# A change to a kernel

A Trainium2 kernel in raw Bass. Each change is traced through the code before it is run; then its result is given, and at the end why.

## The inputs

The reference program's inputs, by name, type and shape:

~~~text
x: float32 [8, 256, 128]
itok_B_0_7: int32 [8]
itok_B_0_3: int32 [8]
L0_cond_wi: float32 [512, 128]
L0_cond_wo: float32 [128, 512]
L0_cond_common_wi_a: float32 [16, 128]
L0_cond_common_wi_b: float32 [512, 16]
L0_cond_common_wo_a: float32 [16, 512]
L0_cond_common_wo_b: float32 [128, 16]
L0_cond_experts_wi_a: float32 [8, 16, 128]
L0_cond_experts_wi_b: float32 [8, 512, 16]
L0_cond_experts_wo_a: float32 [8, 16, 512]
L0_cond_experts_wo_b: float32 [8, 128, 16]
L0_ffn_Wg: float32 [4, 128, 4]
L0_ffn_bg: float32 [4, 4]
L0_ffn_W1: float32 [4, 128, 512]
L0_ffn_b1: float32 [4, 512]
L0_ffn_W2: float32 [4, 512, 128]
L0_ffn_b2: float32 [4, 128]
L1_cond_lora_A: float32 [4, 16, 128]
L1_cond_lora_B: float32 [4, 128, 16]
L1_cond_lang_embed: float32 [4, 128]
L1_ffn_w1_w: float32 [512, 128]
L1_ffn_w1_s: float32 [512]
L1_ffn_w2_w: float32 [512, 128]
L1_ffn_w2_s: float32 [512]
L1_ffn_h1_w: float32 [512, 512]
L1_ffn_h1_s: float32 [512]
L1_ffn_h2_w: float32 [512, 512]
L1_ffn_h2_s: float32 [512]
L1_ffn_w3_w: float32 [128, 512]
L1_ffn_w3_s: float32 [128]
~~~

## The kernel

This version passes the check below. Parts that the changes do not touch are left out, as marked.

~~~python
from contextlib import ExitStack
import concourse.bass as bass
from concourse import mybir
ACT = mybir.ActivationFunctionType
ALU = mybir.AluOpType
AX_X = mybir.AxisListType.X
F32 = mybir.dt.float32
F32R = mybir.dt.float32r
I32 = mybir.dt.int32
P = 128
BATCHES, SEQ, D = 8, 256, 128
TOKENS = BATCHES * SEQ
CHUNK = 512
CHUNKS = TOKENS // CHUNK
PER_CHUNK = CHUNK // SEQ
F = 512
FC = F // P
RANK = 16
LORA_EXPERTS, LANGS = 8, 4
COND_ALPHA = 2.0
EXPERTS, ROUNDS = 4, 4
# ... lines 22 to 32 stand in the diff
PREP = 3
PREP_AT = (2, 6, 10)
LATE = FFN_PIECES - PREP * (ROUNDS - 1)
MOE_PIECES = 2 * EXPERTS * F // F
V_B1, V_B2, V_S1, V_S2, V_H1, V_H2, V_S3, V_WG = 0, 16, 20, 24, 28, 32, 36, 37
V_N = V_WG + ROUNDS * EXPERTS
MERGES = 2 * BATCHES + 2
# ... lines 40 to 45 left out
GATE_OPS = 14
CONSTS = 5 + EXPERTS
GATE_HALF = 8
# ... lines 49 to 66 left out
def adaln_ffn(nc, x_t, batch_ids, cond_base, lora_all, lang_lora, lang_embed,
              moe_w, vecs, gate_bias, ffn_w, out_t):
    ctx = ExitStack()
    with ctx:
# ... lines 71 to 74 left out
        x0 = sb("x0", [P, CHUNKS, CHUNK], F32)
        cur = sb("cur", [P, CHUNKS, CHUNK], F32)
        xhi = sb("xhi", [P, CHUNKS, CHUNK], F32R)
        xlo = sb("xlo", [P, CHUNKS, CHUNK], F32R)
        moe_hi = sb("moe_hi", [P, 2, EXPERTS * F], F32R)
        moe_lo = sb("moe_lo", [P, 2, EXPERTS * F], F32R)
# ... lines 81 to 83 left out
        lang_lo = sb("lang_lo", [P, BATCHES, D], F32R)
        hid_hi = sb("hid_hi", [P, 2, FC, CHUNK], F32R)
        hid_lo = sb("hid_lo", [P, 2, FC, CHUNK], F32R)
        act_out = sb("act_out", [P, 2, 2, CHUNK], F32)
        cw_all = sb("cw_all", [P, 2, EXPERTS, CHUNK], F32)
        prod = sb("prod", [P, 2, CHUNK], F32)
        stage = sb("stage", [P, RING * F], F32)
# ... lines 91 to 97 left out
        wg = sb("wg", [P, ROUNDS, SQ], F32R)
        wg_now = sb("wg_now", [P, SQ], F32R)
        ids = sb("ids", [1, 2 * BATCHES], I32)
        blank = sb("blank", [P, P], F32)
        upper = sb("upper", [SQ, EXPERTS, EXPERTS], F32)
        need = sb("need", [SQ, EXPERTS], F32)
        turned = sb("turned", [SQ, BLOCKS, SQ], F32)
# ... lines 105 to 117 left out
        tanh_gap = sb("tanh_gap", [SQ, BLOCKS, EXPERTS], F32)
        cw_tok = sb("cw_tok", [SQ, BLOCKS, SQ], F32)
        cw_row = sb("cw_row", [SQ, CHUNK], F32)
# ... lines 121 to 134 stand in the diff
        moe_in = [sem(f"moe_in{i}") for i in range(4)]
        ffn_in = [sem(f"ffn_in{i}") for i in range(2)]
        const_done = sem("const_done")
        x0_hi, x0_split = sem("x0_hi"), sem("x0_split")
        merge_done = sem("merge_done")
        merge_free = sem("merge_free")
        mer_hi_done, mer_lo_done = sem("mer_hi_done"), sem("mer_lo_done")
        moe_hi_done, moe_lo_done = sem("moe_hi_done"), sem("moe_lo_done")
        cond_h_done = sem("cond_h_done")
        relu_hi, relu_lo = sem("relu_hi"), sem("relu_lo")
        cond_cur, cond_xhi = sem("cond_cur"), sem("cond_xhi")
# ... lines 146 to 148 left out
        y_done = sem("y_done")
# ... lines 150 to 152 left out
        xhi_done, xs_done = sem("xhi_done"), sem("xs_done")
        logit_done, gate_step, tanh_done = sem("logit_done"), sem("gate_step"), sem("tanh_done")
        wg_step, wg_done = sem("wg_step"), sem("wg_done")
# ... lines 156 to 160 left out
        evac_done = sem("evac_done")
# ... lines 162 to 164 left out
        low_done = [sem(f"low_done{i}") for i in range(2)]
        out_done = sem("out_done")
# ... lines 167 to 178 stand in the diff
            return (0, 2, 6, 4)[f] if c < CHUNKS - 1 else FC + 2 * (f % 2)
        def out_bank(c):
# ... lines 181 to 196 left out
        def raw_piece(rnd, i, last):
            if last:
                return ffn_raw[:, i, :]
            return ffn_raw[:, bass.ds(PREP * rnd + i, 1), :].rearrange("p i f -> p (i f)")
        def batch_cols(b):
            return slice(SEQ * (b % PER_CHUNK), SEQ * (b % PER_CHUNK) + SEQ)
# ... lines 203 to 221 stand in the diff
                e = sp.value_load(ids[0:1, BATCHES + b:BATCHES + b + 1], min_val=0, max_val=LANGS - 1)
                sp.dma_start(lang_f[b // 4][0:RANK, b % 4, :],
                             lang_lora[bass.ds(e, 1), :, :].rearrange("e r n -> (e r) n")).then_inc(lang_in, 16)
                sp.dma_start(emb[:, b:b + 1],
                             lang_embed[bass.ds(e, 1), :].rearrange("e d -> d e")).then_inc(lang_in, 16)
            def store_gate(slot, turned, read, stored):
                sp.wait_ge(cw_turned, turned)
                if read is not None:
                    sp.wait_ge(cw_ready[slot], read)
# ... lines 231 to 233 left out
                sp.wait_ge(cw_stored, stored)
            def broadcast_gate(slot):
                sp.dma_start(cw_all[:, slot, :, :].rearrange("p e t -> p (e t)"),
# ... lines 237 to 244 stand in the diff
                counts = [(sp.to_reg(2 * pair + slot + 1), sp.to_reg(32 * pair + 16 * slot + 16),
                           sp.to_reg(2 * EXPERTS * pair + EXPERTS * (slot - 1) + ADD0)) for slot in range(2)]
                for slot, (turned, stored, gated) in enumerate(counts):
                    store_gate(slot, turned, read, stored)
                    sp.wait_ge(add_done, gated)
# ... lines 250 to 258 left out
        def _(pool):
            pool.memset(blank[:], 0.0).then_inc(const_done, 1)
            pool.memset(wg_raw[:], 0.0).then_inc(const_done, 1)
            pool.memset(cw_tok[:], 0.0).then_inc(const_done, 1)
            pool.memset(upper[:], 1.0).then_inc(const_done, 1)
            for i in range(EXPERTS):
                pool.memset(need[:, i:i + 1], 2.0 - i).then_inc(const_done, 1)
# ... lines 266 to 292 stand in the diff
                    return
                pool.wait_ge(prod_done, n + 1)
                pool.wait_ge(add_done, ADD0 + n)
                if last and e == 0:
                    pool.tensor_tensor(cur[:, c, :], cur[:, c, :], x0[:, c, :], ALU.add).then_inc(res_done, 1)
                    pool.wait_ge(res_done, c + 1)
                pool.tensor_tensor(cur[:, c, :], cur[:, c, :], prod[:, s % 2, :], ALU.add).then_inc(add_done, 1)
# ... lines 300 to 308 stand in the diff
            pool.wait_ge(ffn_lo_done, LATE)
            pool.dma_start(ffn_raw[:, 0:LATE, :], ffn_w[:, RING:FFN_PIECES, :]).then_inc(ffn_in[1], 16)
# ... lines 311 to 315 left out
            for c in range(CHUNKS):
# ... lines 317 to 321 left out
                if c == 0:
                    pool.wait_ge(xhi_done, CHUNKS * ROUNDS)
                    pool.tensor_tensor(xlo[:, CHUNKS - 1, :], cur[:, CHUNKS - 1, :],
                                       xhi[:, CHUNKS - 1, :].bitcast(F32), ALU.subtract).then_inc(xs_done, 1)
        @block.tensor
        def _(pe):
            def product(out, w_hi, w_lo, r_hi, r_lo, start, stop):
                pe.matmul(out, w_hi, r_hi, start=start, stop=False)
                mm = pe.matmul(out, w_hi, r_lo, start=False, stop=stop and w_lo is None)
# ... lines 331 to 363 stand in the diff
                for f in range(FC):
                    w = slice(f * P, (f + 1) * P)
                    mm = product(bank[:, 2 * (b % 2) + f // 2, (f % 2) * SEQ:(f % 2 + 1) * SEQ],
                                 mer_hi[:, b % AHEAD, 0, w], mer_lo[:, b % AHEAD, 0, w],
                                 xhi[:, b // PER_CHUNK, cols], xlo[:, b // PER_CHUNK, cols], True, True)
# ... lines 369 to 390 stand in the diff
                    pe.wait_ge(xs_done, CHUNKS * rnd + c + 1)
                for f in pieces:
                    if s != 0 or not isinstance(rnd, int) or rnd:
# ... lines 394 to 397 left out
            def expert_out(n, s):
                e = s % EXPERTS
                pe.wait_ge(add_done, n + 1)
                for fc in range(FC):
                    if fc % 2 == 0:
                        pe.wait_ge(lo_done, 2 * n + fc // 2 + 1)
                    w = slice(e * F + fc * D, e * F + (fc + 1) * D)
                    mm = product(bank[:, 4 + s % 2, :], moe_hi[:, 1, w], moe_lo[:, 1, w],
                                 hid_hi[:, s % 2, fc, :], hid_lo[:, s % 2, fc, :], fc == 0, fc == FC - 1)
# ... lines 407 to 415 stand in the diff
                    pe.wait_ge(unit_done, FC * (c - 1) + LAST // 2 + 1)
                for j in range(PER_CHUNK):
                    b, t = PER_CHUNK * c + j, slice(j * SEQ, (j + 1) * SEQ)
                    mm = product(bank[:, project_bank(c), t], lang_hi[:, b, :], lang_lo[:, b, :], xhi[:, c, t], xlo[:, c, t],
                                 True, True)
                mm.then_inc(proj_done, 1)
            def round_steps(rnd, last):
                for s in range(STEPS):
                    n = STEPS * rnd + s
                    if s < STEPS - 1:
# ... lines 426 to 445 stand in the diff
                        pe.wait_ge(low_any_done, 1)
                        pe.reg_load(inexact, low_any[0:1, 0:1].bitcast(I32))
                    expert_out(n, s)
# ... lines 449 to 482 stand in the diff
                round_steps(rnd, False)
            round_steps(ROUNDS - 1, True)
            def gated(c, f, w_lo):
                at = gated_bank(c, f)
# ... lines 487 to 503 left out
            def contract(out, piece, w, t, w_lo):
                for i in range(FC):
# ... lines 506 to 509 left out
                    at, cols = piece(i, w)
                    mm = product(out, ffn_hi[:, at, cols], w_lo and ffn_lo[:, at, cols],
# ... lines 512 to 514 left out
            def wide(kind, c, o, w_lo):
                at = wide_at(kind, c)
# ... lines 517 to 526 left out
                first = 2 + FC * (kind - H1)
# ... lines 528 to 546 left out
                ffn(None)
            with pe.Else():
# ... lines 549 to 570 stand in the diff
                        act.wait_ge(lo_done, 2 * n + f // 2 - 1)
                    act.wait_ge(h_done, FC * n + f + 1)
                    act.activation(act_out[:, f // 2, f % 2, :], bank[:, f, :], ACT.Gelu_apprx_tanh,
                                   bias=vec[:, V_B1 + e * FC + f:V_B1 + e * FC + f + 1]).then_inc(g_done, 1)
                    if f % 2 == 1:
                        if f == 1:
                            act.wait_ge(y_done, Y_COND if first else n + Y_COND - 1)
# ... lines 578 to 583 stand in the diff
                    b, t = PER_CHUNK * c + j, slice(j * SEQ, (j + 1) * SEQ)
                    act.activation(xhi[:, c, t], bank[:, project_bank(c), t], ACT.Identity, bias=emb[:, b:b + 1])\
                       .then_inc(z_hi, 1)
# ... lines 587 to 604 stand in the diff
                        act.activation(weight_piece(ffn_hi, rnd, i), raw_piece(rnd, i, last), ACT.Copy)\
                           .then_inc(ffn_hi_done, 1)
            def relu_high(b):
                act.wait_ge(cond_h_done, b + 1)
                if b >= 2:
                    act.wait_ge(y_done, b - 1)
                act.activation(hid_hi[:, b % 2, 0:2, :], bank[:, 2 * (b % 2):2 * (b % 2) + 2, :], ACT.Relu)\
                   .then_inc(relu_hi, 1)
            def x0_high(c):
                act.wait_ge(x_in[c], 16)
# ... lines 615 to 650 stand in the diff
            with act.Fori(0, ROUNDS - 1) as rnd:
                round_steps(rnd, False)
            round_steps(ROUNDS - 1, True)
            def high(t, pr, done, count):
                if pr == 0 and t < 2:
                    act.wait_ge(y_done, Y_MOE - 1 + t)
# ... lines 657 to 660 left out
            for kind, c in FFN_STAGES:
# ... lines 662 to 684 left out
                elif kind < W3:
                    t, at, v = hidden_at(kind, c), wide_at(kind, c), V_H1 if kind == H1 else V_H2
                    for o in range(FC):
# ... lines 688 to 692 left out
                        if o >= 2 and (kind, c) == LAST_STAGE:
                            act.wait_ge(gelu_done, FC * at + o + 1)
                            act.activation(l1_hi(t)[:, o, :], unsplit(t)[:, o, :], ACT.Copy).then_inc(hi_done, 1)
# ... lines 696 to 698 left out
        def _(dve):
            def x0_low(c):
# ... lines 701 to 729 stand in the diff
                                  .to_broadcast([SQ, BLOCKS, EXPERTS]), ALU.add).then_inc(gate_step, 1)
                dve.wait_ge(gate_step, at + 2)
                dve.tensor_tensor(logit[:], turned[:, :, 0:EXPERTS], logit_lo[:], ALU.add).then_inc(gate_step, 1)
                dve.wait_ge(gate_step, at + 3)
                dve.tensor_tensor(beats[:], logit[:].unsqueeze(3).to_broadcast(shape),
                                  logit[:].unsqueeze(2).to_broadcast(shape), ALU.is_ge).then_inc(gate_step, 1)
                dve.tensor_reduce(top[:], logit[:], AX_X, ALU.max).then_inc(gate_step, 1)
                dve.wait_ge(gate_step, at + 4)
                dve.tensor_tensor(beats_up[:].rearrange("p t i j -> p t (i j)"),
                                  beats[:].rearrange("p t i j -> p t (i j)"),
                                  upper[:].rearrange("p i j -> p (i j)").unsqueeze(1)
                                  .to_broadcast([SQ, BLOCKS, EXPERTS * EXPERTS]), ALU.mult).then_inc(gate_step, 1)
                dve.wait_ge(gate_step, at + 5)
                dve.tensor_tensor(below[:], logit[:], top[:].unsqueeze(2).to_broadcast([SQ, BLOCKS, EXPERTS]),
                                  ALU.subtract).then_inc(gate_step, 1)
                dve.wait_ge(gate_step, at + 6)
                dve.tensor_tensor(net[:], beats_up[:], beats_up[:].rearrange("p t i j -> p t j i"),
                                  ALU.subtract).then_inc(gate_step, 1)
            def gate_choice(q):
                at = GATE_OPS * q + GATE_HALF
                dve.wait_ge(gate_step, at)
                dve.tensor_reduce(wins[:], net[:], AX_X, ALU.add).then_inc(gate_step, 1)
                dve.wait_ge(gate_step, at + 1)
                dve.tensor_tensor(chosen[:], wins[:], need[:].unsqueeze(1).to_broadcast([SQ, BLOCKS, EXPERTS]),
                                  ALU.is_ge).then_inc(gate_step, 1)
                dve.wait_ge(gate_step, at + 2)
                dve.tensor_tensor(below_ch[:], below[:], chosen[:], ALU.mult).then_inc(gate_step, 1)
                dve.tensor_scalar(half_chosen[:], chosen[:], 0.5, None, ALU.mult).then_inc(gate_step, 1)
                dve.wait_ge(gate_step, at + 3)
                dve.tensor_reduce(second[:], below_ch[:], AX_X, ALU.add).then_inc(gate_step, 1)
                dve.wait_ge(gate_step, at + 5)
                dve.scalar_tensor_tensor(half_gap[:], second[:].unsqueeze(2).to_broadcast([SQ, BLOCKS, EXPERTS]),
                                         -0.5, below[:], ALU.mult, ALU.add).then_inc(gate_step, 1)
            def gate_weights(q, first=False):
                dve.wait_ge(tanh_done, q + 1)
                dve.scalar_tensor_tensor(cw_tok[:, :, 0:EXPERTS], tanh_gap[:], 1.0, half_chosen[:],
                                         ALU.add, ALU.mult).then_inc(cw_done, 1)
                dve.wait_ge(cw_done, q + 1)
                if not first:
                    dve.wait_ge(cw_stored, 16 * q)
                dve.transpose(cw_row[:], cw_tok[:].rearrange("p t r -> p (t r)")).then_inc(cw_turned, 1)
# ... lines 771 to 776 left out
            def mixture_sum(rnd, s):
# ... lines 778 to 784 left out
                if e == EXPERTS - 1:
                    dve.wait_ge(prod_done, n + 1)
                    dve.wait_ge(add_done, ADD0 + n)
                    dve.tensor_tensor(cur[:, c, :], cur[:, c, :], prod[:, s % 2, :], ALU.add).then_inc(add_done, 1)
# ... lines 789 to 819 stand in the diff
                        dve.wait_ge(low_max_done, FFN_PIECES)
# ... lines 821 to 845 left out
            def split_gate():
# ... lines 847 to 853 left out
                dve.tensor_tensor(wg[:, :, EXPERTS:2 * EXPERTS], wg_raw[:, :, 0:EXPERTS],
                                  wg[:, :, 0:EXPERTS].bitcast(F32), ALU.subtract).then_inc(wg_step, 1)
                dve.wait_ge(wg_step, 3)
                dve.tensor_copy(wg_now[:], wg[:, 0, :]).then_inc(wg_done, 1)
            def relu_low(b):
                dve.wait_ge(relu_hi, b + 1)
# ... lines 860 to 897 stand in the diff
            def stage_low(t, pr):
# ... lines 899 to 976 left out
~~~

## The check

Each version is built for the chip and then run in the instruction-level simulator with its race detector on. The run must end, and the outputs must be finite and agree with the reference within bounds. A version can fail by a data race, a semaphore race, a deadlock, NaN or inf, wrong values, a read of memory that it has not written, or a refusal by the build. The simulator fills memory that was never written with NaN and refuses most reads of bytes that still belong to an earlier tile. The race detector takes semaphore waits and drains, with what follows from them, as order. Queue order serves between TensorE's matmuls and transposes, except in the row-tile case below; on another engine it does not order a compute instruction's write after an earlier compute instruction's read, whatever the distance. It also counts as data races, when nothing orders them, two engines on one PSUM bank and 32-partition quadrant, reads included; two matmuls from different row tiles of one tiling mode into one bank and quadrant; and two Pool instructions in which different Q7 cores both read or both write the same 16 partitions, the cores being counted from each operand's start partition. A wait on an engine's compute instruction covers its earlier compute instructions. Most reads of SBUF or PSUM bytes last written under another tensor's name are refused, padding included.

## Change 1, to the kernel above

~~~diff
--- before.py
+++ after.py
@@ -22,11 +22,12 @@
 STEPS = CHUNKS * EXPERTS
 SQ = 32
 BLOCKS = CHUNK // SQ
-EARLY = 6
 AHEAD = 4
 LORA_W = D + F + F + D
-LOAD_AFTER = [0, 1, 3, 4]
-MOE_AT = {0: [0], 1: [1], 2: [2], 3: [3], 5: [4, 5], 6: [6, 7]}
+LOAD_AFTER = {3: 1, 5: 2, 7: 3}
+PAIRS = BATCHES // 2
+FIRST_MERGES = 6
+SCRATCH = 6
 FFN_PIECES = 3 + 2 * FC
 WARM, KEEP_WARM = 12, 2
 RING = 9
@@ -121,14 +122,15 @@
         cw_dram = nc.dram_tensor("cw_dram", [2, EXPERTS * CHUNK], F32).ap()
         base = cur[:, CHUNKS - 2:CHUNKS, :]
         lora = stage[:, 0:2 * LORA_W].rearrange("p (h n) -> p h n", h=2)
-        lang_f = [at.rearrange("p h (b n) -> p (h b) n", n=2 * D) for at in (act_out[:, 0, :, :], prod[:])]
+        lang_f = [stage[:, 2 * LORA_W + i * 8 * D:2 * LORA_W + (i + 1) * 8 * D].rearrange("p (b n) -> p b n", n=2 * D)
+                  for i in range(2)]
         mer_hi = ffn_hi[:, 0:2 * AHEAD, :].rearrange("p (b m) f -> p b m f", m=2)
         mer_lo = ffn_lo[:, 0:2 * AHEAD, :].rearrange("p (b m) f -> p b m f", m=2)
         moe_raw = cw_all[:].rearrange("p s e t -> p s (e t)")
         silu = stage[:, 0:FC * CHUNK].rearrange("p (f t) -> p f t", t=CHUNK)
         ffn_raw = stage[:].rearrange("p (i f) -> p i f", f=F)
         bank = ctx.enter_context(nc.psum_tensor("bank", [P, 8, CHUNK], F32))
-        MERGE, GATE, LAST = 6, 7, 3
+        MERGE, GATE, LAST, GATE_FIRST = 6, 7, 3, 5
         x_in = [sem(f"x_in{c}") for c in range(CHUNKS)]
         ids_in, base_in, lang_in, small_in = (sem(n) for n in ("ids_in", "base_in", "lang_in", "small_in"))
         lora_in = [sem(f"lora_in{b}") for b in range(BATCHES)]
@@ -167,12 +169,23 @@
         block = ctx.enter_context(nc.Block())
         def lora_rows(b):
             return slice(32 * (b % 4), 32 * (b % 4) + 2 * RANK)
-        def merged(m):
-            return cur[:, m - 2, :] if m in (2, 3) else act_out[:, 1, m % 2, :]
-        def merge_bank(m):
-            return GATE if m % 2 == 1 and m not in (11, 15) else MERGE
-        def merge_before(m):
-            return max(k for k in range(m) if merge_bank(k) == merge_bank(m))
+        def merge_of(k):
+            return 2 * (k // 4) + k % 2, k % 4 // 2
+        def merge_index(b, kind):
+            return 4 * (b // 2) + 2 * kind + b % 2
+        def merged(k):
+            j = k % SCRATCH
+            return act_out[:, j // 2, j % 2, :] if j < 4 else prod[:, j - 4, :]
+        def merge_bank(k):
+            return (6, 7, 4, 5, 2, 3)[k] if k < FIRST_MERGES else MERGE + k % 2
+        def merge_before(k):
+            return max(i for i in range(k) if merge_bank(i) == merge_bank(k))
+        def moe_pieces(p):
+            return (2 * p, 2 * p + 1)
+        def cond_bank(c):
+            return 5 if c == CHUNKS - 1 else 4
+        def gate_bank(q):
+            return GATE_FIRST if isinstance(q, int) and q == 0 else GATE
         def project_bank(c):
             return LAST if c == CHUNKS - 1 else GATE
         def gated_bank(c, f):
@@ -203,19 +216,17 @@
         @block.sync
         def _(sp):
             sp.dma_start(ids[:], batch_ids).then_inc(ids_in, 16)
-            sp.dma_start(base, cond_base).then_inc(base_in, 16)
             sp.wait_ge(ids_in, 16)
             for b in range(BATCHES):
                 e = sp.value_load(ids[0:1, b:b + 1], min_val=0, max_val=LORA_EXPERTS - 1)
                 sp.dma_start(lora[lora_rows(b), b // 4, :],
                              lora_all[bass.ds(e, 1), :, :].rearrange("e r n -> (e r) n")).then_inc(lora_in[b], 16)
                 if b in LOAD_AFTER:
-                    c = LOAD_AFTER.index(b)
+                    c = LOAD_AFTER[b]
                     sp.dma_start(x0[:, c, :], x_t[:, c * CHUNK:(c + 1) * CHUNK]).then_inc(x_in[c], 16)
-                if b == 2:
-                    for i in range(4):
-                        half = slice((i % 2) * 2 * F, (i % 2 + 1) * 2 * F)
-                        sp.dma_start(moe_raw[:, i // 2, half], moe_w[:, i // 2, half]).then_inc(moe_in[i], 16)
+            for i in range(4):
+                half = slice((i % 2) * 2 * F, (i % 2 + 1) * 2 * F)
+                sp.dma_start(moe_raw[:, i // 2, half], moe_w[:, i // 2, half]).then_inc(moe_in[i], 16)
             sp.dma_start(vec[:], vecs).then_inc(small_in, 16)
             sp.dma_start(gbias[:], gate_bias.to_broadcast([SQ, ROUNDS * EXPERTS])).then_inc(small_in, 16)
             for b in range(BATCHES):
@@ -237,8 +248,7 @@
                              cw_dram[slot:slot + 1, :].to_broadcast([P, EXPERTS * CHUNK])).then_inc(cw_ready[slot], 16)
             for slot in range(2):
                 store_gate(slot, slot + 1, None, 16 * slot + 16)
-            sp.wait_ge(moe_lo_done, MOE_PIECES)
-            for slot in range(2):
+                sp.wait_ge(moe_lo_done, MOE_PIECES)
                 broadcast_gate(slot)
             with sp.Fori(1, ROUNDS * CHUNKS // 2) as pair:
                 read = sp.to_reg(16 * pair)
@@ -266,27 +276,24 @@
             pool.wait_ge(const_done, 4)
             pool.affine_select(out=upper[:], in_=upper[:], compare_op=ALU.is_gt, fill=0.0, base=0,
                                pattern=[[-1, EXPERTS], [1, EXPERTS]], channel_multiplier=0).then_inc(const_done, 1)
-            def conditioned_low(c):
-                pool.wait_ge(cond_cur, c + 1)
-                pool.wait_ge(cond_xhi, c + 1)
-                pool.tensor_tensor(xlo[:, c, :], cur[:, c, :], xhi[:, c, :].bitcast(F32), ALU.subtract)\
-                    .then_inc(xs_done, 1)
-            for b in range(-1, BATCHES):
-                for m in range(2 * b + 5 if b >= 0 else 0, min(2 * b + 7, 2 * BATCHES)):
-                    pool.wait_ge(mer_hi_done, m + 1)
-                    pool.tensor_tensor(mer_lo[:, m // 2 % AHEAD, m % 2, :], merged(m),
-                                       mer_hi[:, m // 2 % AHEAD, m % 2, :].bitcast(F32), ALU.subtract)\
-                        .then_inc(mer_lo_done, 1)
-                    if m == 2 * b + 5 and b % 2 == 0 and b >= 2:
-                        conditioned_low(b // 2 - 1)
-                if b == 6:
-                    conditioned_low(CHUNKS - 2)
-                for i in MOE_AT.get(b, ()):
-                    piece = slice((i % EXPERTS) * F, (i % EXPERTS + 1) * F)
-                    pool.wait_ge(moe_hi_done, i + 1)
-                    pool.tensor_tensor(moe_lo[:, i // EXPERTS, piece], moe_raw[:, i // EXPERTS, piece],
-                                       moe_hi[:, i // EXPERTS, piece].bitcast(F32), ALU.subtract)\
-                        .then_inc(moe_lo_done, 1)
+            def merged_low(k):
+                b, kind = merge_of(k)
+                pool.wait_ge(mer_hi_done, k + 1)
+                pool.tensor_tensor(mer_lo[:, b % AHEAD, kind, :], merged(k),
+                                   mer_hi[:, b % AHEAD, kind, :].bitcast(F32), ALU.subtract).then_inc(mer_lo_done, 1)
+            def moe_low(i):
+                piece = slice((i % EXPERTS) * F, (i % EXPERTS + 1) * F)
+                pool.wait_ge(moe_hi_done, i + 1)
+                pool.tensor_tensor(moe_lo[:, i // EXPERTS, piece], moe_raw[:, i // EXPERTS, piece],
+                                   moe_hi[:, i // EXPERTS, piece].bitcast(F32), ALU.subtract)\
+                    .then_inc(moe_lo_done, 1)
+            for k in range(FIRST_MERGES):
+                merged_low(k)
+            for p in range(PAIRS):
+                for half, i in enumerate(moe_pieces(p)):
+                    for k in range(4 * p + 2 * half + 6, min(4 * p + 2 * half + 8, 2 * BATCHES)):
+                        merged_low(k)
+                    moe_low(i)
             def mixture_add(rnd, s, last):
                 n, c, e = STEPS * rnd + s, s // EXPERTS, s % EXPERTS
                 if e == EXPERTS - 1:
@@ -300,9 +307,8 @@
             pool.wait_ge(merge_done, MERGES)
             pool.dma_start(ffn_raw, ffn_w[:, 0:RING, :]).then_inc(ffn_in[0], 16)
             for i in range(2):
-                pool.wait_ge(cond_xhi, CHUNKS - 1 + i)
+                pool.wait_ge(xs_done, CHUNKS - 1 + i)
                 pool.memset(prod[:, i, :], 0.0).then_inc(add_done, 1)
-            conditioned_low(CHUNKS - 1)
             with pool.Fori(0, ROUNDS - 1) as rnd:
                 for s in range(STEPS):
                     mixture_add(rnd, s, False)
@@ -331,33 +337,37 @@
                 if w_lo is None:
                     return mm
                 return pe.matmul(out, w_lo, r_hi, start=False, stop=stop)
-            def merge(m):
-                if m >= 2:
-                    pe.wait_ge(merge_free, merge_before(m) + 1)
-                if m in (13, 17):
-                    pe.wait_ge(gate_step, GATE_OPS * (m // 4 - 3) + 1)
-                if m >= 2 * BATCHES:
-                    pe.wait_ge(lang_in, 32 * BATCHES)
-                    for j in range(4):
-                        factors = lang_f[m - 2 * BATCHES][0:RANK, j, :]
-                        mm = pe.matmul(bank[:, merge_bank(m), j * D:(j + 1) * D], factors[:, 0:D], factors[:, D:2 * D],
-                                       start=True, stop=True)
-                    mm.then_inc(merge_done, 1)
-                    return
-                b, rows, half = m // 2, lora_rows(m // 2), m // 2 // 4
+            def merge_pair(k):
+                b, kind = merge_of(k)
+                if k >= FIRST_MERGES:
+                    pe.wait_ge(merge_free, merge_before(k + 1) + 1)
                 pe.wait_ge(lora_in[b], 16)
-                if m % 2 == 0:
-                    pe.matmul(bank[:, merge_bank(m), :], lora[rows, half, 0:D], lora[rows, half, D:D + F],
-                              start=True, stop=True).then_inc(merge_done, 1)
-                else:
-                    for fc in range(FC):
-                        a = D + F + fc * P
-                        mm = pe.matmul(bank[:, merge_bank(m), fc * D:(fc + 1) * D], lora[rows, half, a:a + P],
-                                       lora[rows, half, D + 2 * F:LORA_W], start=True, stop=True)
-                    mm.then_inc(merge_done, 1)
+                pe.wait_ge(lora_in[b + 1], 16)
+                for fc in range(FC if kind else 1):
+                    for i in range(2):
+                        rows, half = lora_rows(b + i), b // 4
+                        if kind == 0:
+                            mm = pe.matmul(bank[:, merge_bank(k + i), :], lora[rows, half, 0:D], lora[rows, half, D:D + F],
+                                           start=True, stop=True)
+                        else:
+                            a = D + F + fc * P
+                            mm = pe.matmul(bank[:, merge_bank(k + i), fc * D:(fc + 1) * D], lora[rows, half, a:a + P],
+                                           lora[rows, half, D + 2 * F:LORA_W], start=True, stop=True)
+                        if fc == (FC - 1 if kind else 0):
+                            mm.then_inc(merge_done, 1)
+            def merge_lang(k):
+                pe.wait_ge(merge_free, merge_before(k) + 1)
+                pe.wait_ge(lang_in, 32 * BATCHES)
+                for j in range(4):
+                    factors = lang_f[k - 2 * BATCHES][0:RANK, j, :]
+                    mm = pe.matmul(bank[:, merge_bank(k), j * D:(j + 1) * D], factors[:, 0:D], factors[:, D:2 * D],
+                                   start=True, stop=True)
+                mm.then_inc(merge_done, 1)
             def cond_hidden(b):
-                pe.wait_ge(mer_lo_done, 2 * b + 1)
+                pe.wait_ge(mer_lo_done, merge_index(b, 0) + 1)
                 pe.wait_ge(x0_split, b // PER_CHUNK + 1)
+                if b == 1:
+                    pe.wait_ge(merge_free, FIRST_MERGES)
                 if b >= 2:
                     pe.wait_ge(relu_lo, b - 1)
                 cols = batch_cols(b)
@@ -369,22 +379,24 @@
                 mm.then_inc(cond_h_done, 1)
             def cond_out(b):
                 c = b // PER_CHUNK
-                pe.wait_ge(mer_lo_done, 2 * b + 2)
+                pe.wait_ge(mer_lo_done, merge_index(b, 1) + 1)
                 pe.wait_ge(relu_lo, b + 1)
-                if c >= 2 and b % PER_CHUNK == 0:
-                    pe.wait_ge(cond_xhi, c - 1)
+                if c >= 1 and b % PER_CHUNK == 0:
+                    pe.wait_ge(xs_done, c)
+                    if c == CHUNKS - 1:
+                        pe.wait_ge(gate_step, 1)
                 for fc in range(FC):
                     w = slice(fc * D, (fc + 1) * D)
                     r = slice((fc % 2) * SEQ, (fc % 2 + 1) * SEQ)
-                    mm = product(bank[:, 4 + c % 2, batch_cols(b)], mer_hi[:, b % AHEAD, 1, w], mer_lo[:, b % AHEAD, 1, w],
+                    mm = product(bank[:, cond_bank(c), batch_cols(b)], mer_hi[:, b % AHEAD, 1, w], mer_lo[:, b % AHEAD, 1, w],
                                  hid_hi[:, b % 2, fc // 2, r], hid_lo[:, b % 2, fc // 2, r], fc == 0, fc == FC - 1)
                 mm.then_inc(y_done, 1)
             def warm(count):
                 for i in range(count):
-                    pe.matmul(bank[:, 4, 0:P], blank[:], blank[:], start=True, stop=True)
-            def logits(c):
-                pe.matmul(bank[0:SQ, GATE, :], wg_now[:], xhi[:, c, :], start=True, stop=False)
-                pe.matmul(bank[0:SQ, GATE, :], wg_now[:], xlo[:, c, :], start=False, stop=True).then_inc(logit_done, 1)
+                    pe.matmul(bank[:, 0, 0:P], blank[:], blank[:], start=True, stop=True)
+            def logits(c, at):
+                pe.matmul(bank[0:SQ, at, :], wg_now[:], xhi[:, c, :], start=True, stop=False)
+                pe.matmul(bank[0:SQ, at, :], wg_now[:], xlo[:, c, :], start=False, stop=True).then_inc(logit_done, 1)
             def expert_in(n, s, rnd, pieces=range(FC)):
                 c, e = s // EXPERTS, s % EXPERTS
                 if e == 0:
@@ -407,9 +419,10 @@
                 mm.then_inc(y_done, 1)
             def project(c):
                 pe.wait_ge(xs_done, CHUNKS * ROUNDS + c + 1)
-                if c == 0:
-                    pe.wait_ge(gate_step, GATE_OPS * (CHUNKS * ROUNDS - 1) + 1)
-                    pe.wait_ge(merge_free, MERGES)
+                if c < 2:
+                    pe.wait_ge(gate_step, GATE_OPS * (CHUNKS * ROUNDS - 2 + c) + 1)
+                    if c == 0:
+                        pe.wait_ge(merge_free, MERGES)
                 elif c < CHUNKS - 1:
                     pe.wait_ge(evac_done, 2 * c)
                 else:
@@ -426,20 +439,18 @@
                         expert_in(n + 1, s + 1, rnd)
                     elif not last:
                         expert_in(n + 1, 0, rnd + 1)
-                    c = s // EXPERTS - 1
-                    if s == 1:
-                        pe.wait_ge(xs_done, CHUNKS * rnd + CHUNKS)
-                        pe.wait_ge(gate_step, GATE_OPS * (CHUNKS * rnd + CHUNKS - 2) + 1)
-                        logits(CHUNKS - 1)
-                    elif s % EXPERTS == 1:
-                        if last:
-                            project(c)
-                        else:
-                            if c == 0:
+                    if s % EXPERTS == EXPERTS - 1:
+                        k = s // EXPERTS + 2
+                        if not (last and k >= CHUNKS):
+                            if k == CHUNKS:
                                 pe.wait_ge(wg_done, rnd + 2)
-                            pe.wait_ge(xs_done, CHUNKS * (rnd + 1) + c + 1)
-                            pe.wait_ge(gate_step, GATE_OPS * (CHUNKS * (rnd + 1) + c - 1) + 1)
-                            logits(c)
+                            pe.wait_ge(xs_done, CHUNKS * (rnd + k // CHUNKS) + k % CHUNKS + 1)
+                            pe.wait_ge(gate_step, GATE_OPS * (CHUNKS * rnd + k - 1) + 1)
+                            if last and k == CHUNKS - 1:
+                                pe.wait_ge(evac_done, 2)
+                            logits(k % CHUNKS, GATE)
+                    elif last and s % EXPERTS == 1 and s > 1:
+                        project(s // EXPERTS - 1)
                     if last and s == STEPS - 1:
                         return
                     if last and s == STEPS - 2:
@@ -449,34 +460,31 @@
             inexact = pe.alloc_register("inexact")
             pe.wait_ge(const_done, 1)
             warm(WARM)
-            for m in range(4):
-                merge(m)
-                if m >= 1:
-                    warm(KEEP_WARM)
-            cond_hidden(0)
-            for m in range(4, EARLY):
-                merge(m)
-            for b in range(BATCHES):
-                c = b // 2 - 1
-                if b + 1 < BATCHES:
-                    cond_hidden(b + 1)
-                if 2 * b + 6 < MERGES:
-                    merge(2 * b + 6)
-                if b == BATCHES - 1:
+            for k in range(0, FIRST_MERGES, 2):
+                merge_pair(k)
+                warm(KEEP_WARM)
+            for p in range(PAIRS):
+                cond_hidden(2 * p)
+                cond_hidden(2 * p + 1)
+                if p < PAIRS - 1:
+                    merge_pair(4 * p + 6)
+                if p == 1:
+                    pe.wait_ge(wg_done, 1)
+                    pe.wait_ge(xs_done, 1)
+                    logits(0, GATE_FIRST)
+                if p == PAIRS - 1:
                     pe.wait_ge(moe_lo_done, 1)
-                    pe.wait_ge(relu_lo, b)
+                    pe.wait_ge(relu_lo, BATCHES - 1)
                     expert_in(0, 0, 0, range(0, 2))
-                cond_out(b)
-                if 2 * b + 7 < MERGES:
-                    merge(2 * b + 7)
-                if b % 2 == 0 and c >= 0:
-                    pe.wait_ge(merge_free, 4 * c + 10)
-                    if c == 0:
-                        pe.wait_ge(wg_done, 1)
-                    else:
-                        pe.wait_ge(gate_step, GATE_OPS * (c - 1) + 1)
-                    pe.wait_ge(xs_done, c + 1)
-                    logits(c)
+                cond_out(2 * p)
+                cond_out(2 * p + 1)
+                if p < PAIRS - 2:
+                    merge_pair(4 * p + 8)
+                elif p == PAIRS - 2:
+                    for k in range(2 * BATCHES, MERGES):
+                        merge_lang(k)
+            pe.wait_ge(merge_free, MERGES)
+            logits(1, GATE)
             expert_in(0, 0, 0, range(2, FC))
             pe.wait_ge(moe_lo_done, MOE_PIECES)
             with pe.Fori(0, ROUNDS - 1) as rnd:
@@ -549,22 +557,22 @@
                 ffn(True)
         @block.scalar
         def _(act):
-            def merged_high(m):
-                if m >= 2 * BATCHES:
-                    act.wait_ge(merge_done, m + 1)
-                    half = m - 2 * BATCHES
+            def merged_high(k):
+                if k >= 2 * BATCHES:
+                    act.wait_ge(merge_done, k + 1)
+                    half = k - 2 * BATCHES
                     act.activation(lang_hi[:, 4 * half:4 * half + 4, :].rearrange("p b d -> p (b d)"),
-                                   bank[:, merge_bank(m), :], ACT.Copy).then_inc(mer_hi_done, 1)
+                                   bank[:, merge_bank(k), :], ACT.Copy).then_inc(mer_hi_done, 1)
                     return
-                b = m // 2
-                act.wait_ge(merge_free, m + 1)
+                b, kind = merge_of(k)
+                act.wait_ge(merge_free, k + 1)
                 if b >= AHEAD:
-                    act.wait_ge(cond_h_done if m % 2 == 0 else y_done, b - AHEAD + 1)
-                act.activation(mer_hi[:, b % AHEAD, m % 2, :], merged(m), ACT.Copy).then_inc(mer_hi_done, 1)
+                    act.wait_ge(cond_h_done if kind == 0 else y_done, b - AHEAD + 1)
+                act.activation(mer_hi[:, b % AHEAD, kind, :], merged(k), ACT.Copy).then_inc(mer_hi_done, 1)
             def tanh_gate(q):
                 act.wait_ge(gate_step, GATE_OPS * q + GATE_OPS)
                 act.activation(tanh_gap[:], half_gap[:], ACT.Tanh).then_inc(tanh_done, 1)
-            def hidden(n, s, first=False):
+            def hidden(n, s, first=False, gate=None):
                 e = s % EXPERTS
                 for f in range(FC):
                     if f % 2 == 0 and not first:
@@ -578,6 +586,8 @@
                         act.wait_ge(g_done, FC * n + f + 1)
                         act.activation(hid_hi[:, s % 2, f - 1:f + 1, :], act_out[:, f // 2, :, :], ACT.Copy)\
                            .then_inc(hi_done, 1)
+                    if f == 1 and gate is not None:
+                        tanh_gate(gate)
             def project_high(c):
                 act.wait_ge(proj_done, c + 1)
                 for j in range(PER_CHUNK):
@@ -587,18 +597,14 @@
             def round_steps(rnd, last):
                 for s in range(STEPS):
                     n = STEPS * rnd + s
+                    c = s // EXPERTS
+                    gate = CHUNKS * rnd + c + 1 if s % EXPERTS == 1 and not (last and c == CHUNKS - 1) else None
                     if s < STEPS - 1:
-                        hidden(n + 1, s + 1)
+                        hidden(n + 1, s + 1, gate=gate)
                     elif not last:
                         hidden(n + 1, 0)
-                    c = s // EXPERTS - 1
-                    if s <= EXPERTS:
-                        if s % EXPERTS == 0:
-                            tanh_gate(CHUNKS * rnd + CHUNKS - 2 + s // EXPERTS)
-                    elif s % EXPERTS == 0 and not last:
-                        tanh_gate(CHUNKS * (rnd + 1) + s // EXPERTS - 2)
-                    elif s % EXPERTS == 1 and last:
-                        project_high(c)
+                    if last and s % EXPERTS == 1 and s > 1:
+                        project_high(c - 1)
                     if s in PREP_AT[:LATE if last else PREP]:
                         i = PREP_AT.index(s)
                         act.wait_ge(ffn_in[1 if last else 0], 16)
@@ -615,36 +621,37 @@
                 act.activation(xhi[:, c, :], x0[:, c, :], ACT.Copy).then_inc(x0_hi, 1)
             def conditioned(c):
                 act.wait_ge(y_done, PER_CHUNK * (c + 1))
+                act.activation(xhi[:, c, :], bank[:, cond_bank(c), :], ACT.Copy).then_inc(cond_xhi, 1)
                 if c >= CHUNKS - 2:
                     act.wait_ge(merge_free, 2 * BATCHES)
-                act.activation(cur[:, c, :], bank[:, 4 + c % 2, :], ACT.Copy).then_inc(cond_cur, 1)
-                act.activation(xhi[:, c, :], bank[:, 4 + c % 2, :], ACT.Copy).then_inc(cond_xhi, 1)
+                act.activation(cur[:, c, :], bank[:, cond_bank(c), :], ACT.Copy).then_inc(cond_cur, 1)
+            def moe_high(i):
+                piece = slice((i % EXPERTS) * F, (i % EXPERTS + 1) * F)
+                act.wait_ge(moe_in[i // 2], 16)
+                act.activation(moe_hi[:, i // EXPERTS, piece], moe_raw[:, i // EXPERTS, piece], ACT.Copy)\
+                   .then_inc(moe_hi_done, 1)
+            act.dma_start(x0[:, 0, :], x_t[:, 0:CHUNK]).then_inc(x_in[0], 16)
+            act.dma_start(base, cond_base).then_inc(base_in, 16)
             act.wait_ge(const_done, 1)
             act.activation(low_any[0:1, :], blank[0:1, 0:1], ACT.Gelu_apprx_tanh)
-            for m in range(4):
-                merged_high(m)
-            x0_high(1)
-            relu_high(0)
-            merged_high(4)
-            for b in range(BATCHES):
-                c = b // 2 - 1
-                if b % 2 == 0 and c >= 0:
-                    conditioned(c)
-                if 2 * b + 5 < MERGES:
-                    merged_high(2 * b + 5)
-                if b % 2 == 0 and b >= 2 and c + 2 < CHUNKS:
-                    x0_high(c + 2)
-                if b + 1 < BATCHES:
-                    relu_high(b + 1)
-                if 2 * b + 6 < MERGES:
-                    merged_high(2 * b + 6)
-                for i in MOE_AT.get(b, ()):
-                    piece = slice((i % EXPERTS) * F, (i % EXPERTS + 1) * F)
-                    act.wait_ge(moe_in[i // 2], 16)
-                    act.activation(moe_hi[:, i // EXPERTS, piece], moe_raw[:, i // EXPERTS, piece], ACT.Copy)\
-                       .then_inc(moe_hi_done, 1)
-                if b % 2 == 1 and c >= 1:
-                    tanh_gate(c - 1)
+            x0_high(0)
+            for k in range(FIRST_MERGES):
+                merged_high(k)
+                if k == 3:
+                    x0_high(1)
+            for p in range(PAIRS):
+                relu_high(2 * p)
+                relu_high(2 * p + 1)
+                for half, i in enumerate(moe_pieces(p)):
+                    for k in range(4 * p + 2 * half + 6, min(4 * p + 2 * half + 8, MERGES)):
+                        merged_high(k)
+                    moe_high(i)
+                    if half == 0 and p + 2 < CHUNKS:
+                        x0_high(p + 2)
+                if p == 2:
+                    tanh_gate(0)
+                if p < CHUNKS - 1:
+                    conditioned(p)
             act.wait_ge(mer_lo_done, 2 * BATCHES)
             hidden(0, 0, True)
             conditioned(CHUNKS - 1)
@@ -701,29 +708,34 @@
                 dve.wait_ge(x0_hi, c + 1)
                 dve.tensor_tensor(xlo[:, c, :], x0[:, c, :], xhi[:, c, :].bitcast(F32), ALU.subtract)\
                    .then_inc(x0_split, 1)
-            def merged_sum(m):
-                if m >= 2 * BATCHES:
-                    half = m - 2 * BATCHES
-                    dve.wait_ge(mer_hi_done, m + 1)
+            def merged_sum(k):
+                if k >= 2 * BATCHES:
+                    half = k - 2 * BATCHES
+                    dve.wait_ge(mer_hi_done, k + 1)
                     pick = slice(4 * half, 4 * half + 4)
-                    dve.tensor_tensor(lang_lo[:, pick, :].rearrange("p b d -> p (b d)"), bank[:, merge_bank(m), :],
+                    dve.tensor_tensor(lang_lo[:, pick, :].rearrange("p b d -> p (b d)"), bank[:, merge_bank(k), :],
                                       lang_hi[:, pick, :].rearrange("p b d -> p (b d)").bitcast(F32),
                                       ALU.subtract).then_inc(merge_free, 1)
                     return
-                b = m // 2
-                if m == 0:
+                if k == 0:
                     dve.wait_ge(base_in, 16)
-                dve.wait_ge(merge_done, m + 1)
-                if m >= 4:
-                    dve.wait_ge(mer_lo_done, m - 1 if m >= EARLY else m - 3)
-                dve.scalar_tensor_tensor(merged(m), bank[:, merge_bank(m), :], COND_ALPHA, base[:, m % 2, :],
+                dve.wait_ge(merge_done, k + 1)
+                if k >= SCRATCH:
+                    dve.wait_ge(mer_lo_done, k - SCRATCH + 1)
+                dve.scalar_tensor_tensor(merged(k), bank[:, merge_bank(k), :], COND_ALPHA, base[:, merge_of(k)[1], :],
                                          ALU.mult, ALU.add).then_inc(merge_free, 1)
+            def conditioned_low(c):
+                dve.wait_ge(cond_xhi, c + 1)
+                dve.wait_ge(cond_cur, c + 1)
+                dve.tensor_tensor(xlo[:, c, :], bank[:, cond_bank(c), :], xhi[:, c, :].bitcast(F32), ALU.subtract)\
+                   .then_inc(xs_done, 1)
             def gate_order(c, rnd):
                 q = CHUNKS * rnd + c
                 at = GATE_OPS * q
+                logit_at = gate_bank(q)
                 shape = [SQ, BLOCKS, EXPERTS, EXPERTS]
                 dve.wait_ge(logit_done, q + 1)
-                dve.transpose(turned[:].rearrange("p t r -> p (t r)"), bank[0:SQ, GATE, :]).then_inc(gate_step, 1)
+                dve.transpose(turned[:].rearrange("p t r -> p (t r)"), bank[0:SQ, logit_at, :]).then_inc(gate_step, 1)
                 dve.wait_ge(gate_step, at + 1)
                 dve.tensor_tensor(logit_lo[:], turned[:, :, EXPERTS:2 * EXPERTS],
                                   gbias[:, bass.ds(EXPERTS * rnd, EXPERTS)].unsqueeze(1)
@@ -789,31 +801,25 @@
             def round_steps(rnd, last):
                 for s in range(STEPS):
                     n, c, e = STEPS * rnd + s, s // EXPERTS, s % EXPERTS
-                    if s <= EXPERTS + 1:
-                        if e == 1:
-                            gate_weights(CHUNKS * rnd + CHUNKS - 2 + c)
-                    elif e == 1 and not last:
-                        gate_weights(CHUNKS * (rnd + 1) + c - 2)
                     if s < STEPS - 1:
                         hidden_low(n + 1, s + 1)
                     elif not last:
                         hidden_low(n + 1, 0)
+                    gated = not (last and c == CHUNKS - 1)
+                    if e == 1 and gated:
+                        gate_weights(CHUNKS * rnd + c + 1)
                     if last and e == 1 and c >= 1:
                         project_low(c - 1)
                     if last and s == STEPS - 1:
                         return
                     mixture_sum(rnd, s)
-                    if s == 1:
-                        gate_order(CHUNKS - 1, rnd)
-                    elif s == 2:
-                        gate_choice(CHUNKS * rnd + CHUNKS - 1)
-                        if not last:
-                            dve.tensor_copy(wg_now[:], wg[:, bass.ds(rnd + 1, 1), :].rearrange("p r e -> p (r e)"))\
-                               .then_inc(wg_done, 1)
-                    elif e == 1 and not last:
-                        gate_order(c - 1, rnd + 1)
-                    elif e == 2 and not last:
-                        gate_choice(CHUNKS * (rnd + 1) + c - 1)
+                    if e == 0 and gated:
+                        gate_choice(CHUNKS * rnd + c + 1)
+                    elif e == EXPERTS - 1 and not (last and c >= CHUNKS - 2):
+                        gate_order((c + 2) % CHUNKS, rnd + (c + 2) // CHUNKS)
+                    if s == 2 * EXPERTS and not last:
+                        dve.tensor_copy(wg_now[:], wg[:, bass.ds(rnd + 1, 1), :].rearrange("p r e -> p (r e)"))\
+                           .then_inc(wg_done, 1)
                     if s in PREP_AT[:LATE if last else PREP]:
                         weight_low(rnd, PREP_AT.index(s), last)
                     if last and s == PREP_AT[LATE - 1] + 1:
@@ -860,38 +866,34 @@
                 dve.scalar_tensor_tensor(hid_lo[:, b % 2, 0:2, :], bank[:, 2 * (b % 2):2 * (b % 2) + 2, :], 0.0,
                                          hid_hi[:, b % 2, 0:2, :].bitcast(F32), ALU.max, ALU.subtract)\
                    .then_inc(relu_lo, 1)
-            for m in range(4):
-                merged_sum(m)
-                if m == 1:
-                    dve.wait_ge(x_in[0], 16)
-                    dve.tensor_copy(xhi[:, 0, :], x0[:, 0, :]).then_inc(x0_hi, 1)
-                    x0_low(0)
-            x0_low(1)
-            merged_sum(4)
-            relu_low(0)
-            for b in range(BATCHES):
-                c = b // 2 - 1
-                if 2 * b + 5 < MERGES:
-                    merged_sum(2 * b + 5)
-                if b % 2 == 0 and c >= 0:
-                    if c + 2 < CHUNKS:
-                        x0_low(c + 2)
-                elif c >= 0:
-                    if c == 0:
-                        dve.wait_ge(const_done, CONSTS)
-                    gate_order(c, 0)
-                if 2 * b + 6 < MERGES:
-                    merged_sum(2 * b + 6)
-                if b + 1 < BATCHES:
-                    relu_low(b + 1)
-                if b == 1:
+            x0_low(0)
+            for k in range(FIRST_MERGES):
+                merged_sum(k)
+                if k == 3:
+                    x0_low(1)
+            for p in range(PAIRS):
+                relu_low(2 * p)
+                relu_low(2 * p + 1)
+                for k in range(4 * p + 6, min(4 * p + 8, MERGES)):
+                    merged_sum(k)
+                if p + 2 < CHUNKS:
+                    x0_low(p + 2)
+                if p == 0:
                     split_gate()
-                if b % 2 == 0 and c >= 1:
-                    gate_choice(c - 1)
-                elif c >= 1:
-                    gate_weights(c - 1, c == 1)
+                if p == 1:
+                    dve.wait_ge(const_done, CONSTS)
+                    gate_order(0, 0)
+                if p == 2:
+                    gate_choice(0)
+                if p == 3:
+                    gate_weights(0, True)
+                for k in range(4 * p + 8, min(4 * p + 10, MERGES)):
+                    merged_sum(k)
+                if p < CHUNKS - 1:
+                    conditioned_low(p)
+            gate_order(1, 0)
+            conditioned_low(CHUNKS - 1)
             hidden_low(0, 0)
-            gate_choice(CHUNKS - 2)
             with dve.Fori(0, ROUNDS - 1) as rnd:
                 round_steps(rnd, False)
             round_steps(ROUNDS - 1, True)
~~~

### Trace

1. Hunks in order.
- Constants: `EARLY` and `MOE_AT` give way to `PAIRS`=4, `FIRST_MERGES`=6, `SCRATCH`=6; `LOAD_AFTER` is redefined.
- Buffers: `lang_f` moves into `stage`; `GATE_FIRST`=5.
- Helpers: merge order, scratch in `act_out`/`prod`, banks.
- sync: x0[0] and `base` loads leave; each gate is broadcast after its own store.
- Pool: new merge/moe order; `conditioned_low` leaves; `prod` memsets wait on `xs_done`.
- PE: `merge_pair`, `merge_lang`, condition waits, warm bank 0, logits bank argument, gate waits, `project`, round steps, prologue.
- ACT: two DMAs, prologue, tanh inside `hidden`.
- DVE: x0 split, sums, `conditioned_low`, gate positions, prologue.

2. `stage` has 9*512=4608 floats. `lora` takes 2*1280=2560, and `lang_f` takes two times 1024, ending at 4608. `ffn_raw` overwrites all of it after `pool.wait_ge(merge_done, MERGES)`. Eight pairs plus two language merges give 18 increments, so every PE reader is covered; the loads precede them through `lora_in` and `lang_in`. Exact fit, no overlap.

3. Merge numbering: k=0..3 are (b0,A),(b1,A),(b0,B),(b1,B); k=10 is (b4,B). `merge_index(4,1)`=8+2+0=10. They agree. In a pair, the two row tiles write different banks. Does a later merge hit a bank still held by another row tile? k=6 waits `merge_free`>=2 (k=0,1 read); k=8 waits 8; k=14 waits 14; k=16 waits 15 and k=17 waits 16. The PSUM page of the Trainium skill says different row tiles may not share a bank at once; each reuse is fenced by the DVE read.

4. First merges occupy banks 4,5,2,3 too. `cond_hidden(0)` uses 0,1, where only warm matmuls wrote, on PE with full rows. `cond_hidden(1)` uses 2,3 after `pe.wait_ge(merge_free, FIRST_MERGES)`, which also frees 4 and 5 for `cond_out(0)` and `logits(0, GATE_FIRST)`.

5. Scratch: `merged_sum(6)` rewrites `act_out[:,0,0,:]`, waiting `mer_lo_done`>=1; Pool's low part follows ACT's high part, so both readers are finished. k=10 rewrites `prod[:,0,:]` after 5, k=15 after 10. mer_hi reuse: k=8 (b4,A) waits `cond_h_done`>=1, k=10 waits `y_done`>=1. Held.

6. Can Pool's memset of `prod` race its own earlier read of k=10, 11? Queue order does not serve here. `xs_done`>=3 comes from `conditioned_low(2)`, which waits `cond_xhi`>=3; ACT had waited `y_done`>=6; PE's `cond_out(4)` and `(5)` waited `mer_lo_done`>=11 and 12. The chain covers both slots, and through `mer_hi_done` the ACT reads. ACT's first `act_out` write in `hidden` follows `act.wait_ge(mer_lo_done, 2 * BATCHES)`.

7. Bank 4 carries chunks 0,1,2. ACT reads it twice, DVE reads after `cond_cur`, and PE's next chunk waits `xs_done`>=c. Chunk 3 uses bank 5, where logits 0 lived: `pe.wait_ge(gate_step, 1)` covers the transpose. `expert_out(0)` reuses bank 4 after `xs_done`>=3; `expert_out(1)` reuses bank 5 after `add_done`>=2, whose second memset waited `xs_done`>=4. No two engines overlap there.

8. Is `base` lost early? It is cur[2:4]; `conditioned(2)` writes cur[2] only after `merge_free`>=16. xhi[c] is rewritten after `y_done`, past `cond_hidden`'s reads and the `x0_low` read that `x0_split` fenced.

9. Deadlock in the prologue, p=0: PE runs hidden 0,1, merge 6, out 0,1 (needs mer_lo 3,4, both before Pool's loop), then merge 8. ACT: relu 0,1, high 6,7, moe 0, x0 2, high 8,9, moe 1, conditioned 0. DVE: relu low 0,1, sums 6,7, x0 2, `split_gate`, sums 8,9, conditioned low 0. Pool: low 6,7, moe 0, low 8,9, moe 1. Each wait points backwards.

10. p=1: PE's logits 0 needs `xs_done`>=1 and `wg_done`>=1, both from DVE p=0; DVE's `gate_order(0, 0)` then gets logit 1 before PE needs sums 12,13. p=2: merge 14 needs free 14; out 4 needs xs 2; ACT 16,17 feed DVE 16,17; `tanh_gate(0)` needs gate_step 14, given by `gate_choice(0)` placed before sum 16. `merged_sum(16)` needs mer_hi 17, which ACT issues before that tanh. p=3: out 6 needs xs 3; then `merge_free`>=18 and logits 1 in bank 7. `conditioned(3)` comes after `hidden(0)`, whose pieces 2,3 PE issues after logits 1; DVE's `gate_order(1, 0)` precedes `conditioned_low(3)` with logit 2 available. No cycle.

11. First expert: pieces 0,1 write banks 0,1 after `relu_lo`>=7; pieces 2,3 come after `cond_out(7)` waited `relu_lo`>=8. `moe_lo_done`>=1 is piece 0, the only weight used.

12. Round gates. s=0 choice 1; s=1 tanh 1 in ACT after f=1, weights 1; s=3 logits and order 2; s=7 3; s=11 next round's 0; s=15 next round's 1. DVE at s=1 waits in `hidden_low` for ACT, whose tanh waits only for choice 1 issued at DVE s=0. PE at s=7 needs gate_step 29, given by order 2 at DVE s=3. At s=15 it needs 57, given by order 4 at s=11. `gate_bank` yields 7 for symbolic q, matching `logits(..., GATE)`. No circle.

13. Gate scratch: order q+1 follows weights q, which waited tanh q+1, hence all 14 ops of q. cw_tok at weights 1 is rewritten after the transpose of 0: this rests on the sum at s=0 waiting for `cw_ready`, in lines left out whose place in the sequence is unchanged. `wg_now` is rewritten at s=8, after DVE's `gate_order(3)` at s=7 saw the last reader through `logit_done`. PE waits `wg_done`>=rnd+2 at s=11.

14. Broadcast of slot 0 now precedes store 1. `sp.wait_ge(moe_lo_done, MOE_PIECES)` stands before each broadcast, so `moe_raw` readers are past, and the DRAM slots differ.

15. Last round: `project(0)` at s=5 uses bank 7 after gate_step 14*14+1, order 14's transpose. Logits 3 at s=7 waits `evac_done`>=2; DVE's `project_low(0)` at s=5 needs only ACT's work at s=5. `project(1)` at s=9 waits 14*15+1. k=4,5 are skipped by PE and DVE alike; ACT omits the tanh at s=13, and DVE omits choice at s=12 and weights at s=13. Counts end level at 16.

16. DVE's `xlo` subtraction takes one PSUM input, which the PSUM page of the Trainium skill allows. x0_hi now comes from ACT alone.

17. Nothing found fails. The riskiest new access is the Pool memset of `prod`, formerly merge scratch; `pool.wait_ge(xs_done, CHUNKS - 1 + i)` closes it through `cond_out`'s `mer_lo_done` wait. Left-out gate and split lines hold the remaining doubt. The forecast is a pass.

Verdict before the run: it passes the check (chance of passing: 83 in 100).

### Result

The version passed the check. It also gave the right result on a Trainium2 chip.

## Why change 1 passed

A near version failed with a data race:

~~~text
PsumBankConflict: PSUM bank conflict (core 0): DVE READ(bank) and the earlier Activation READ(bank) both use PSUM bank 4, partitions 0-31, and nothing orders them: the earlier instruction is Activation instruction #22 and engine DVE is only synchronized with Activation instructions through #21.
Prior Instruction I-3495 : ACT Activation out=[dt.float32@cur_set:[[2048, 128], [1, 512]]] in=[dt.float32@bank_set+2048:[[4096, 128], [1, 512]], 0, 1, 0] func=ActivationFunctionType.Copy  update:S[cond_cur]++1
[cut]
~~~

From that version to this one:

~~~diff
--- before.py
+++ after.py
@@ -727,4 +727,5 @@
             def conditioned_low(c):
                 dve.wait_ge(cond_xhi, c + 1)
+                dve.wait_ge(cond_cur, c + 1)
                 dve.tensor_tensor(xlo[:, c, :], bank[:, cond_bank(c), :], xhi[:, c, :].bitcast(F32), ALU.subtract)\
                    .then_inc(xs_done, 1)
~~~

The easiest place to break is the end of a condition chunk. `conditioned(c)` on ScalarE reads `bank[:, cond_bank(c), :]` twice: first into `xhi`, which raises `cond_xhi`, then into `cur`, which raises `cond_cur`. `conditioned_low(c)` on VectorE reads the same bank to form `xlo`.

A wait on `cond_xhi` covers only the first ScalarE copy. The second could still be reading. The `act.wait_ge(merge_free, 2 * BATCHES)` that stands between the two for chunks 2 and 3 adds no delay, because ScalarE already waited for that count in `merged_high(15)`.

`dve.wait_ge(cond_cur, c + 1)` closes this: it follows the last ScalarE read of the bank. The near version lacks exactly that line. Its message names a VectorE read against a ScalarE read of bank 4, the earlier one being the copy that updates `cond_cur` (instruction #22), with synchronisation only through #21, likely the `cond_xhi` copy.

The deciding rule is in the check and the message: two engines on one PSUM bank and quadrant need an order, reads included. The PSUM page of the Trainium skill agrees, measuring a collision for ScalarE-read with VectorE-read. The near version on a chip: not run.

The trace in hindsight. The forecast was right. Step 7 decided it: bank 4 is read twice by ScalarE and "DVE reads after `cond_cur`". Step 17 ranked the `prod` memset as riskiest instead; that access is closed as stated, since `cond_out(4)` and `cond_out(5)` wait `mer_lo_done` at 11 and 12, and the third `xs_done` follows both.

Recounted: 2560 + 2048 = 4608 floats, 18 merge increments, gate waits 29 and 57.

Step 13 rested on left-out lines for `cw_ready`, and step 15 on left-out lines for `evac_done`; the pass shows no race reported there in the simulator, and the chip run gave the right result.

To carry over. When a subtraction moves to another engine and reads PSUM directly, check that its wait follows the last read of that bank by the other engine, not merely the instruction that produced its SBUF operand.
